# A change to a kernel

A Trainium2 kernel in Tile for eight cores. Each change is traced through the code before it is run; then its result is given, and at the end why.

## The inputs

From the reference program:

~~~python
kernel_name = 'mk_sandwich_d2_jaxref_r8_d471f6'
~~~

The reference program's inputs, by name, type and shape, before any split over the cores:

~~~text
L0_attn_x: bfloat16 [2, 1024, 128]
L0_attn_Wq: bfloat16 [128, 128]
L0_attn_Wk: bfloat16 [128, 128]
L0_attn_Wv: bfloat16 [128, 128]
L0_attn_Wproj: bfloat16 [128, 128]
L0_attn_bproj: bfloat16 [128]
L0_attn_Wpre: bfloat16 [128, 128]
L0_attn_bpre: bfloat16 [128]
L0_attn_pi: bfloat16 [1]
L0_ffn_router_weight: bfloat16 [8, 128]
L0_ffn_ff_pre_act_weight: bfloat16 [8, 512, 128]
L0_ffn_gate_weight: bfloat16 [8, 512, 128]
L0_ffn_ff_post_act_weight: bfloat16 [8, 128, 512]
L1_attn_Wq: bfloat16 [128, 128]
L1_attn_Wk: bfloat16 [32, 128]
L1_attn_Wv: bfloat16 [32, 128]
L1_attn_Wo: bfloat16 [128, 128]
L1_attn_E: bfloat16 [255, 8]
L1_ffn_fc1_A: bfloat16 [32, 128, 64]
L1_ffn_fc1_B: bfloat16 [32, 64, 512]
L1_ffn_fc2_A: bfloat16 [32, 512, 64]
L1_ffn_fc2_B: bfloat16 [32, 64, 128]
L1_ffn_fc1_logits: bfloat16 [32]
L1_ffn_fc2_logits: bfloat16 [32]
~~~

## The kernel

This version passes the check below.

~~~python
import numpy as np
import ml_dtypes
from concourse import mybir
import concourse.bass as bass
AF = mybir.ActivationFunctionType
OP = mybir.AluOpType
AX = mybir.AxisListType
f32 = mybir.dt.float32
bf = mybir.dt.bfloat16
ALL = ("core_a", "core_b", "hbm")
GROUPS = [list(range(8))]
RS8 = float(1.0 / np.sqrt(8.0))
def input_shard_spec():
    return {
        "L0_attn_x": ("core_a", ("core_b", "hbm"), None),
        "L0_ffn_ff_pre_act_weight": (ALL, None, None),
        "L0_ffn_gate_weight": (ALL, None, None),
        "L0_ffn_ff_post_act_weight": (ALL, None, None),
        "L1_ffn_fc1_B": (None, None, ALL),
        "L1_ffn_fc2_A": (None, ALL, None),
    }
def _consts():
    p = np.arange(128)
    cb = np.zeros((128, 144), np.float32)
    cb[:, :128] = np.eye(128)
    cb[:, 128:144] = (p[:, None] // 8) == np.arange(16)[None]
    ce = np.zeros((128, 1024), np.float32)
    v = np.arange(512)
    j = 254 - np.clip(v - 128, 0, 254)
    for half in range(2):
        ce[:, 512 * half:512 * (half + 1)] = (p[:, None] + 128 * half) == j[None]
    pc = np.zeros((8, 128, 8), np.float32)
    for r in range(8):
        qb = r % 4
        pc[r, :, 0] = qb == 0
        pc[r, :, 1] = qb != 0
        pc[r, :, 2] = qb == 3
        pc[r, :, 3] = qb != 3
        for rr in range(1, 4):
            pc[r, :, 4 + rr] = qb + rr >= 4
    return cb.astype(ml_dtypes.bfloat16), ce.astype(ml_dtypes.bfloat16), pc
def kernel(tc, ins, outs):
    nc = tc.nc
    out = outs[0]
    cbn, cen, pcn = _consts()
    cb_d = nc.inline_tensor(cbn, name="cst_bf")
    ce_d = nc.inline_tensor(cen, name="cst_e")
    pc_d = nc.inline_tensor(pcn, name="cst_core")
    idf_d = nc.inline_tensor(np.eye(128, dtype=np.float32), name="cst_idf")
    pid = nc.partition_id()
    qb = pid % 4
    bat = pid // 4
    slots = [None] + [bat * 4 + (qb + rr) % 4 for rr in range(1, 4)]
    with tc.sbuf_pool(name="sb", bufs=1) as sb, tc.psum_pool(name="ps", bufs=1) as ps, \
            tc.tile_pool(name="dr", bufs=1, space=bass.MemoryType.DRAM) as dr:
        def mm(dt=f32):
            n = 512 if dt == f32 else 1024
            return ps.tile([128, n], dt, name="mm", tag="mm", bufs=1)
        def big(dt=f32):
            n = 1024 if dt == f32 else 2048
            return ps.tile([128, n], dt, name="S", tag="S", bufs=3)
        def ob():
            return ps.tile([128, 512], f32, name="O", tag="O", bufs=1)
        def tmp(shape, dt, name, bufs=2):
            return sb.tile(shape, dt, name=name, tag=name, bufs=bufs)
        def gather(dst, src):
            with tc.collective(replica_groups=GROUPS, shared_outs=[dst], sems=1) as cc:
                (recv,) = cc.sems
                inc = cc.remote_dma_broadcast_einops(dst, src, remote_sem=recv, repeat="R p f -> S p R f")
                cc.wait_inc(recv, inc, acquire=[dst])
        X = sb.tile([128, 2, 128], bf, name="X")
        x = ins["L0_attn_x"]
        nc.sync.dma_start(out=X[:], in_=x[0].rearrange("(n p) c -> p n c", p=128))
        cb = sb.tile([128, 144], bf, name="cb")
        nc.scalar.dma_start(out=cb[:], in_=cb_d[:, :])
        ident = cb[:, 0:128]
        msk = cb[:, 128:144]
        W0 = {}
        for k, e in (("Wq", nc.sync), ("Wk", nc.scalar), ("Wpre", nc.sync), ("Wv", nc.scalar)):
            W0[k] = sb.tile([128, 128], bf, name="W0" + k)
            e.dma_start(out=W0[k][:], in_=ins["L0_attn_" + k][:, :])
        bpre_r = sb.tile([1, 128], bf, name="bpre_r")
        nc.sync.dma_start(out=bpre_r[:], in_=ins["L0_attn_bpre"][:].unsqueeze(0))
        pib = sb.tile([128, 1], bf, name="pib")
        nc.sync.dma_start(out=pib[:], in_=ins["L0_attn_pi"][:].partition_broadcast(128))
        EW = sb.tile([128, 3, 4, 128], bf, name="EW")
        for i, k in enumerate(("ff_pre_act_weight", "gate_weight")):
            nc.sync.dma_start(out=EW[:, i], in_=ins["L0_ffn_" + k][0].rearrange("(n p) c -> p n c", p=128))
        nc.sync.dma_start(out=EW[:, 2], in_=ins["L0_ffn_ff_post_act_weight"][0].rearrange("h (n c) -> h n c", n=4))
        W0["Wproj"] = sb.tile([128, 128], bf, name="W0Wproj")
        nc.sync.dma_start(out=W0["Wproj"][:], in_=ins["L0_attn_Wproj"][:, :])
        rw_s = sb.tile([8, 128], bf, name="rw_s")
        nc.sync.dma_start(out=rw_s[:], in_=ins["L0_ffn_router_weight"][:, :])
        pc = sb.tile([128, 8], f32, name="pc")
        nc.sync.dma_start(out=pc[:], in_=pc_d[bass.ds(pid, 1)].rearrange("a p c -> p (a c)"))
        brow = sb.tile([128, 128], bf, name="brow")
        idf = sb.tile([128, 128], f32, name="idf")
        L1w = {k: sb.tile([rows, 128], bf, name="L1" + k) for k, rows in (("Wq", 128), ("Wk", 32), ("Wv", 32), ("Wo", 128))}
        Es = sb.tile([128, 2, 8], bf, name="Es")
        ce = sb.tile([128, 1024], bf, name="ce")
        A1 = sb.tile([128, 32, 64], bf, name="A1")
        B1 = sb.tile([128, 16, 64], bf, name="B1")
        A2 = sb.tile([64, 32, 64], bf, name="A2")
        B2 = sb.tile([128, 16, 128], bf, name="B2")
        lg = sb.tile([128, 2, 32], bf, name="lg")
        def touch(dsts, src):
            for d in dsts:
                nc.gpsimd.tensor_copy(d, src)
        def loads_b(src):
            touch([brow[0:1, 0:1], idf[0:1, 0:1], ce[0:1, 0:1]] + [L1w[k][0:1, 0:1] for k in L1w], src)
            nc.sync.dma_start(out=brow[:], in_=ins["L0_attn_bproj"][:].partition_broadcast(128))
            nc.sync.dma_start(out=idf[:], in_=idf_d[:, :])
            for k in L1w:
                nc.sync.dma_start(out=L1w[k][:], in_=ins["L1_attn_" + k][:, :])
            nc.gpsimd.memset(Es[:], 0.0)
            nc.sync.dma_start(out=Es[:, 0], in_=ins["L1_attn_E"][0:128, :])
            nc.sync.dma_start(out=Es[0:127, 1], in_=ins["L1_attn_E"][128:255, :])
            nc.sync.dma_start(out=ce[:], in_=ce_d[:, :])
        def loads_c(src):
            touch([A1[0:1, 0, 0:1], B1[0:1, 0, 0:1], A2[0:1, 0, 0:1], B2[0:1, 0, 0:1], lg[0:1, 0, 0:1], lg[0:1, 1, 0:1]], src)
            for i in (1, 2):
                nc.sync.dma_start(out=lg[:, i - 1], in_=ins["L1_ffn_fc%d_logits" % i][:].partition_broadcast(128))
            nc.sync.dma_start(out=A1[:], in_=ins["L1_ffn_fc1_A"].rearrange("p i r -> i p r"))
            nc.sync.dma_start(out=B1[:], in_=ins["L1_ffn_fc1_B"].rearrange("(n a) r f -> (a r) n f", a=2))
            nc.sync.dma_start(out=A2[:], in_=ins["L1_ffn_fc2_A"].rearrange("p f r -> f p r"))
            nc.sync.dma_start(out=B2[:], in_=ins["L1_ffn_fc2_B"].rearrange("(n a) r f -> (a r) n f", a=2))
        nhalf = sb.tile([128, 2], f32, name="nhalf")
        nc.gpsimd.memset(nhalf[:], -0.5)
        warm = sb.tile([128, 512], bf, name="warm")
        nc.vector.memset(warm[:], 0.0)
        ones = sb.tile([1, 512], bf, name="ones")
        nc.gpsimd.memset(ones[:], 1.0)
        def rstd(var, n):
            ve = tmp([128, n], f32, "ve%d" % n, 3)
            nc.vector.tensor_scalar(ve[:], var, 1e-5, None, OP.add)
            rs = tmp([128, n], f32, "rs%d" % n, 3)
            nc.gpsimd.tensor_tensor(rs[:], ve[:], nhalf[:, 0:n], OP.pow)
            return rs
        def ln_stats(src):
            st = tmp([128, 6], f32, "st", 3)
            nc.vector.bn_stats(st[:], src)
            mv = tmp([128, 2], f32, "mv", 3)
            nc.vector.bn_aggr(mv[:], st[:])
            return mv[:, 0:1], rstd(mv[:, 1:2], 1)[:]
        def layernorm(dst, src):
            m, r = ln_stats(src)
            nc.vector.tensor_scalar(dst, src, m, r, OP.subtract, OP.mult)
        def ln_res_ln(y, res, x_new, x_ln):
            m, r = ln_stats(y)
            z = tmp([128, 128], f32, "z_res", 3)
            nc.vector.scalar_tensor_tensor(z[:], y, r, res, OP.mult, OP.add)
            layernorm(x_ln, z[:])
            mr = tmp([128, 1], f32, "mr", 3)
            nc.gpsimd.tensor_tensor(mr[:], m, r, OP.mult)
            nc.gpsimd.tensor_scalar(x_new, z[:], mr[:], None, OP.subtract)
        def adv(g, n=1):
            for _ in range(n):
                next(g, None)
        def drain(*gens):
            gens = list(gens)
            while gens:
                for g in list(gens):
                    try:
                        next(g)
                    except StopIteration:
                        gens.remove(g)
        def gseq(*gens):
            for g in gens:
                yield from g
        ET = mybir.EngineType
        ms = tc.manual_schedule(engines={ET.PE})
        ms.__enter__()
        wp = mm()
        for _ in range(9):
            nc.tensor.matmul(wp[:], warm[:, 0:128], warm[:], start=True, stop=True)
        st = sb.tile([128, 2, 6], f32, name="st2")
        mv = sb.tile([128, 2, 2], f32, name="mv2")
        for t in range(2):
            nc.vector.bn_stats(st[:, t], X[:, t])
        for t in range(2):
            nc.vector.bn_aggr(mv[:, t], st[:, t])
        rs2 = rstd(mv[:, :, 1], 2)
        mskf = sb.tile([128, 16], f32, name="mskf")
        nc.vector.tensor_copy(mskf[:], msk)
        xn = sb.tile([128, 2, 128], bf, name="xn")
        for t in range(2):
            nc.vector.tensor_scalar(xn[:, t], X[:, t], mv[:, t, 0:1], rs2[:, t:t + 1], OP.subtract, OP.mult)
        xnT = sb.tile([128, 4, 256], bf, name="xnT")
        p = mm(bf)
        for t in range(2):
            nc.tensor.transpose(p[:, t * 128:(t + 1) * 128], xn[:, t], ident)
        nc.vector.tensor_copy(xnT[:, 0], p[:, 0:256])
        xnA = sb.tile([128, 8, 256], bf, name="xnA")
        gather(xnA[:], xnT[:, 0])
        Va = sb.tile([128, 8, 16, 9], bf, name="Va0")
        nc.gpsimd.memset(Va[:, 0:2], 1.0)
        nc.gpsimd.memset(Va[:, 2:8], 1.0)
        pis = sb.tile([128, 1], f32, name="pis")
        kT = sb.tile([128, 4, 256], bf, name="kT0")
        preT = sb.tile([128, 4, 256], bf, name="preT")
        EL = sb.tile([128, 8, 256], bf, name="EL")
        qz = sb.tile([128, 16, 256], bf, name="qz0")
        qT = sb.tile([128, 256], bf, name="qT0")
        xno = sb.tile([128, 2, 128], f32, name="xno")
        resid = sb.tile([128, 2, 128], f32, name="resid")
        def qzb(quad, qt):
            for h in range(4 * quad, 4 * quad + 4):
                nc.vector.tensor_scalar(qz[:, h, qt * 128:(qt + 1) * 128], qT[:, qt * 128:(qt + 1) * 128], mskf[:, h:h + 1], None, OP.mult)
        def pre_mm(p, r):
            nc.tensor.matmul(p, bpre_r[:], ones[:, 0:256], start=True, stop=False)
            nc.tensor.matmul(p, W0["Wpre"][:], xnT[:, r], start=False, stop=True)
        def pre_act(p):
            th = tmp([128, 256], f32, "th", 2)
            nc.scalar.activation(th[:], p, AF.Tanh, scale=0.5)
            return th
        def pre_dve(p, th, r):
            nc.vector.scalar_tensor_tensor(preT[:, r], th[:], 1.0, p, OP.add, OP.mult)
        def v_mm(p, r):
            for t in range(2):
                nc.tensor.matmul(p[:, t * 128:(t + 1) * 128], xnT[:, r, t * 128:t * 128 + 128], W0["Wv"][:], start=True, stop=True)
        def v_dve(p, r):
            nc.vector.tensor_copy(Va[:, 2 * r:2 * r + 2, :, 0:8].rearrange("p n h d -> p (n h) d"), p[:, 0:256].rearrange("p (n d) -> p n d", d=8))
        def el_mm(p, r):
            for t in range(2):
                nc.tensor.matmul(p[:, t * 256:(t + 1) * 256], preT[:, r, t * 128:(t + 1) * 128], preT[:, 0], start=True, stop=True)
        def el_act(p, r):
            nc.scalar.activation(EL[:, 2 * r:2 * r + 2], p[:].rearrange("p (n q) -> p n q", n=2), AF.Exp, scale=pis[:])
        def rgen(r):
            nc.vector.tensor_copy(xnT[:, r:r + 1], xnA[:, bass.ds(slots[r], 1)])
            p = big()
            nc.tensor.matmul(p[:, 0:256], W0["Wk"][:], xnT[:, r], start=True, stop=True)
            pre_mm(p[:, 512:768], r)
            nc.vector.tensor_copy(kT[:, r], p[:, 0:256])
            yield
            th = pre_act(p[:, 512:768])
            pv = mm()
            v_mm(pv, r)
            yield
            pre_dve(p[:, 512:768], th, r)
            v_dve(pv, r)
            yield
            pe = mm()
            el_mm(pe, r)
            yield
            el_act(pe, r)
        pa = big()
        nc.tensor.matmul(pa[:, 0:256], W0["Wq"][:], xnT[:, 0], start=True, stop=True)
        nc.tensor.matmul(pa[:, 512:768], W0["Wk"][:], xnT[:, 0], start=True, stop=True)
        nc.vector.tensor_scalar(qT[:], pa[:, 0:256], RS8, None, OP.mult)
        nc.scalar.copy(kT[:, 0], pa[:, 512:768])
        pb_ = big()
        pre_mm(pb_[:, 0:256], 0)
        v_mm(pb_[:, 512:768], 0)
        th0 = pre_act(pb_[:, 0:256])
        qzb(0, 0)
        WA = sb.tile([128, 8, 1536], bf, name="WA")
        rwT = sb.tile([128, 8], f32, name="rwT")
        def g_moe_w():
            WT = sb.tile([128, 3, 4, 128], bf, name="WTo")
            p = big(bf)
            for i in range(3):
                for c in range(4):
                    nc.tensor.transpose(p[:, (4 * i + c) * 128:(4 * i + c + 1) * 128], EW[:, i, c], ident)
                yield
                nc.vector.tensor_copy(WT[:, i], p[:, 512 * i:512 * i + 512].rearrange("p (n c) -> p n c", n=4))
            gather(WA[:], WT[:].rearrange("p a n c -> p (a n c)"))
        def g_router_w():
            p = mm(bf)
            nc.tensor.transpose(p[:, 0:8], rw_s[:], ident[0:8, 0:8])
            yield
            nc.vector.tensor_copy(rwT[:], p[:, 0:8])
        W1 = sb.tile([128, 4, 128], bf, name="W1")
        W2 = sb.tile([128, 4, 128], bf, name="W2")
        def g_l1ffn_w():
            wse = []
            for i in range(2):
                mx = sb.tile([128, 1], f32, name="lmx%d" % i)
                nc.vector.reduce_max(mx[:], lg[:, i], AX.X)
                nmx = sb.tile([128, 1], f32, name="lnm%d" % i)
                nc.gpsimd.tensor_scalar(nmx[:], mx[:], -1.0, None, OP.mult)
                yield
                ex = sb.tile([128, 32], f32, name="lex%d" % i)
                sm = sb.tile([128, 1], f32, name="lsm%d" % i)
                nc.scalar.activation(ex[:], lg[:, i], AF.Exp, bias=nmx[:], accum_out=sm[:])
                yield
                rc = sb.tile([128, 1], f32, name="lrc%d" % i)
                nc.vector.reciprocal(rc[:], sm[:])
                w = sb.tile([128, 16], f32, name="lw%d" % i)
                e2 = ex[:].rearrange("p (n a) -> p n a", a=2)
                for a in range(2):
                    s = slice(64 * a, 64 * a + 64)
                    nc.gpsimd.tensor_scalar(w[s, :], e2[s, :, a], rc[s, :], None, OP.mult)
                wse.append(w)
                yield
            A1T = sb.tile([128, 16, 128], bf, name="A1T")
            A2T = sb.tile([128, 16, 64], bf, name="A2T")
            for qr in range(4):
                p = mm(bf)
                for j in range(4):
                    blk = qr * 4 + j
                    nc.tensor.transpose(p[:, j * 128:(j + 1) * 128], A1[:, 2 * blk:2 * blk + 2].rearrange("p a r -> p (a r)"), ident)
                yield
                wb = wse[0][:, qr * 4:qr * 4 + 4].unsqueeze(2).to_broadcast([128, 4, 128])
                nc.vector.tensor_tensor(A1T[:, qr * 4:qr * 4 + 4], p[:, 0:512].rearrange("p (n c) -> p n c", n=4), wb, OP.mult)
                yield
            for qr in range(2):
                p = mm(bf)
                for j in range(8):
                    blk = qr * 8 + j
                    nc.tensor.transpose(p[:, j * 64:(j + 1) * 64], A2[:, 2 * blk:2 * blk + 2].rearrange("p a r -> p (a r)"), ident[0:64, 0:64])
                yield
                wb = wse[1][:, qr * 8:qr * 8 + 8].unsqueeze(2).to_broadcast([128, 8, 64])
                nc.vector.tensor_tensor(A2T[:, qr * 8:qr * 8 + 8], p[:, 0:512].rearrange("p (n c) -> p n c", n=8), wb, OP.mult)
                yield
            W12o = sb.tile([128, 128], bf, name="W12o")
            p = mm()
            for blk in range(16):
                nc.tensor.matmul(p[:, 0:64], A1T[:, blk], B1[:, blk], start=blk == 0, stop=blk == 15)
                if blk == 7:
                    yield
            yield
            nc.vector.tensor_copy(W12o[:, 0:64], p[:, 0:64])
            yield
            p = mm()
            for blk in range(16):
                nc.tensor.matmul(p[:, 0:64], B2[:, blk], A2T[:, blk], start=blk == 0, stop=blk == 15)
                if blk == 7:
                    yield
            yield
            nc.vector.tensor_copy(W12o[:, 64:128], p[:, 0:64])
            W12 = sb.tile([128, 8, 128], bf, name="W12")
            gather(W12[:], W12o[:])
            for _ in range(4):
                yield
            nc.gpsimd.tensor_copy(W1[:].rearrange("p j (a f) -> p (j a) f", a=2), W12[:, :, 0:64])
            W2t = sb.tile([128, 4, 128], bf, name="W2t")
            nc.gpsimd.tensor_copy(W2t[:].rearrange("p j (a f) -> p (j a) f", a=2), W12[:, :, 64:128])
            yield
            yield
            p = mm(bf)
            for j in range(4):
                nc.tensor.transpose(p[:, j * 128:(j + 1) * 128], W2t[:, j], ident)
            yield
            nc.vector.tensor_copy(W2[:], p[:, 0:512].rearrange("p (n c) -> p n c", n=4))
        WT1 = {"Wk": sb.tile([128, 4, 32], bf, name="L1Tk"), "Wqp": sb.tile([128, 4, 4, 8], bf, name="L1Tqp"),
               "Wqr": sb.tile([128, 16, 16, 8], bf, name="L1Tqr"), "Wv": sb.tile([128, 32], bf, name="L1Tv"),
               "Wo": sb.tile([128, 128], bf, name="L1To")}
        T = sb.tile([128, 496], bf, name="T")
        Tm = sb.tile([128, 240], bf, name="Tm")
        Tp = sb.tile([128, 240], bf, name="Tp")
        efar = sb.tile([128, 4], f32, name="efar")
        def g_l1attn_T():
            p = mm()
            for half in range(2):
                nc.tensor.matmul(p[0:8, :], Es[:, half], ce[:, 512 * half:512 * (half + 1)], start=half == 0, stop=half == 1)
            yield
            exs = sb.tile([8, 512], bf, name="exs")
            nc.vector.tensor_copy(exs[:], p[0:8, :])
            exd = dr.tile([8, 512], bf, name="exd")
            nc.sync.dma_start(out=exd[:], in_=exs[:])
            for i in range(16):
                nc.sync.dma_start(out=T[8 * i:8 * i + 8, :], in_=exd[:, 15 - i:15 - i + 496])
        def g_l1attn_E():
            ef = sb.tile([128, 4], f32, name="ef")
            nc.gpsimd.tensor_copy(ef[:, 0:1], T[:, 495:496])
            nc.gpsimd.tensor_copy(ef[:, 1:2], T[:, 0:1])
            t0 = sb.tile([128, 2], f32, name="t0")
            nc.gpsimd.tensor_tensor(t0[:, 0:1], ef[:, 0:1], pc[:, 0:1], OP.mult)
            nc.gpsimd.tensor_tensor(t0[:, 1:2], ef[:, 1:2], pc[:, 2:3], OP.mult)
            nc.gpsimd.tensor_scalar(Tm[:], T[:, 0:240], pc[:, 1:2], t0[:, 0:1], OP.mult, OP.add)
            nc.gpsimd.tensor_scalar(Tp[:], T[:, 256:496], pc[:, 3:4], t0[:, 1:2], OP.mult, OP.add)
            df = sb.tile([128, 1], f32, name="df")
            nc.gpsimd.tensor_tensor(df[:], ef[:, 1:2], ef[:, 0:1], OP.subtract)
            nc.gpsimd.tensor_scalar(efar[:], pc[:, 4:8], df[:], ef[:, 0:1], OP.mult, OP.add)
            yield
        def g_l1attn_w():
            for k, n in (("Wq", 128), ("Wk", 32), ("Wv", 32), ("Wo", 128)):
                p = ps.tile([128, 1024], bf, name="O", tag="O", bufs=1)
                nc.tensor.transpose(p[:, 0:n], L1w[k][:], ident[0:n, 0:n])
                yield
                if k == "Wk":
                    nc.vector.tensor_copy(WT1[k][:], p[:, 0:32].unsqueeze(1).to_broadcast([128, 4, 32]))
                elif k == "Wq":
                    t = sb.tile([128, 128], bf, name="L1Tq")
                    nc.vector.tensor_scalar(t[:], p[:, 0:n], RS8, None, OP.mult)
                    t2 = WT1["Wqp"]
                    nc.gpsimd.tensor_copy(t2[:], t[:].rearrange("p (g a d) -> p a g d", g=4, a=4))
                    for a in range(4):
                        nc.gpsimd.tensor_copy(WT1["Wqr"][:, 4 * a:4 * a + 4], t2[:, a].unsqueeze(2).to_broadcast([128, 4, 16, 8]))
                else:
                    nc.vector.tensor_copy(WT1[k][:], p[:, 0:n])
                yield
        def run_steps(steps, fa={}, fm={}, fb={}, late=0):
            n = len(steps)
            Ss, Ps, due = {}, {}, {}
            Oc = {}
            def qk(i):
                q = steps[i]
                S = ps.tile([128, 2, 4, 128], f32, name="S", tag="S", bufs=3)
                qt, quad = q["qt"], q["quad"]
                for u, kt in enumerate(q["pr"]):
                    nb = q["near"](qt, kt) if q["near"] else None
                    nc.tensor.matmul(S[:, u], q["lhs"](qt, kt), q["qz"][:, 4 * quad:4 * quad + 4, qt * 128:(qt + 1) * 128],
                                     start=True, stop=True)
                    if nb is not None:
                        nb(S[:, u], quad)
                Ss[i] = S
            def av(i):
                q = steps[i]
                qt, quad = q["qt"], q["quad"]
                if q["first"]:
                    if qt in q["before"]:
                        q["before"][qt](Oc.get(qt - 1))
                    Oc[qt] = ob()[:, 0:144].rearrange("p (h d) -> p h d", d=9)
                P = Ps.pop(i)
                for u, kt in enumerate(q["pr"]):
                    for hq in range(4):
                        h = 4 * quad + hq
                        nc.tensor.matmul(Oc[qt][:, h], P[:, u, hq], q["v"](kt, h), start=q["first"] and u == 0 and hq == 0,
                                         stop=q["last"] and u == 1 and hq == 3, skip_group_check=True)
            nq = [0]
            def upto(k):
                while nq[0] <= min(k, n - 1):
                    qk(nq[0])
                    nq[0] += 1
            upto(0 if late else 1)
            for i in range(n):
                for f in fa.get(i, ()):
                    f()
                if i >= late:
                    upto(i + 2)
                q = steps[i]
                P = tmp([128, 2, 4, 128], bf, "P", 5)
                nc.scalar.activation(P[:], Ss.pop(i)[:], AF.Exp)
                for f in fm.get(i, ()):
                    f()
                if i < late:
                    upto(i + 1)
                if q["EL"] is not None:
                    P2 = tmp([128, 2, 4, 128], bf, "P2", 5)
                    e = q["EL"][:, q["pr"][0]:q["pr"][0] + 2, q["qt"] * 128:(q["qt"] + 1) * 128]
                    (nc.gpsimd if q["pool"] else nc.vector).tensor_tensor(P2[:], P[:], e.unsqueeze(2).to_broadcast([128, 2, 4, 128]), OP.mult)
                    P = P2
                Ps[i] = P
                due.setdefault(i + (3 if q["pool"] else 1), []).append(i)
                for j in due.pop(i, ()):
                    av(j)
                for f in fb.get(i, ()):
                    f()
            for k in sorted(due):
                for j in due[k]:
                    av(j)
            return Oc
        x1 = sb.tile([128, 2, 128], f32, name="x1")
        x1lT = sb.tile([128, 2, 128], bf, name="x1lT")
        gw = sb.tile([128, 2, 8], f32, name="gw")
        gwh = sb.tile([128, 2, 8], f32, name="gwh")
        def l0_norm(O):
            on = tmp([128, 16, 8], bf, "on")
            rec = tmp([128, 16], f32, "rec")
            nc.vector.reciprocal(rec[:], O[:, :, 8])
            nc.vector.tensor_tensor(on[:], O[:, :, 0:8], rec[:].unsqueeze(2).to_broadcast([128, 16, 8]), OP.mult)
            return on
        def g_ln_res_ln(y, res, x_new, x_ln):
            st = tmp([128, 6], f32, "st4", 4)
            nc.vector.bn_stats(st[:], y)
            mv = tmp([128, 2], f32, "mv4", 4)
            nc.vector.bn_aggr(mv[:], st[:])
            r = rstd(mv[:, 1:2], 1)[:]
            yield
            z = tmp([128, 128], f32, "z_res", 3)
            nc.vector.scalar_tensor_tensor(z[:], y, r, res, OP.mult, OP.add)
            st2 = tmp([128, 6], f32, "st4", 4)
            nc.vector.bn_stats(st2[:], z[:])
            mv2 = tmp([128, 2], f32, "mv4", 4)
            nc.vector.bn_aggr(mv2[:], st2[:])
            r2 = rstd(mv2[:, 1:2], 1)[:]
            mr = tmp([128, 1], f32, "mr", 3)
            nc.gpsimd.tensor_tensor(mr[:], mv[:, 0:1], r, OP.mult)
            nc.gpsimd.tensor_scalar(x_new, z[:], mr[:], None, OP.subtract)
            yield
            nc.vector.tensor_scalar(x_ln, z[:], mv2[:, 0:1], r2, OP.subtract, OP.mult)
        def g_l0_post(qt, on):
            p = mm(bf)
            nc.tensor.transpose(p[:, 0:128], on[:].rearrange("p h d -> p (h d)"), ident)
            yield
            onT = tmp([128, 128], bf, "onT")
            nc.vector.tensor_copy(onT[:], p[:, 0:128])
            yield
            p = mm()
            nc.tensor.matmul(p[:, 0:128], onT[:], W0["Wproj"][:], start=True, stop=True)
            yield
            y = tmp([128, 128], f32, "y")
            nc.vector.tensor_tensor(y[:], p[:, 0:128], resid[:, qt], OP.add)
            xl = tmp([128, 128], f32, "xl")
            yield from g_ln_res_ln(y[:], X[:, qt], x1[:, qt], xl[:])
            yield
            p = mm()
            nc.tensor.transpose(p[:, 0:128], xl[:], idf[:])
            yield
            xlT = tmp([128, 128], f32, "xlT")
            nc.vector.tensor_copy(xlT[:], p[:, 0:128])
            nc.vector.tensor_copy(x1lT[:, qt], p[:, 0:128])
            yield
            p = mm()
            nc.tensor.matmul(p[:, 0:8], xlT[:], rwT[:], start=True, stop=True)
            yield
            l = tmp([128, 8], f32, "l")
            nc.vector.tensor_copy(l[:], p[:, 0:8])
            t8 = tmp([128, 8], f32, "t8")
            nc.vector.max(t8[:], l[:])
            t9 = tmp([128, 8], f32, "t9")
            nc.vector.memset(t9[:], -3.0e38)
            nc.vector.tensor_copy(t9[:, 0:2], t8[:, 0:2])
            nb = tmp([128, 1], f32, "nb")
            nc.vector.tensor_scalar(nb[:], t8[:, 0:1], t8[:, 1:2], -0.5, OP.add, OP.mult)
            t = tmp([128, 8], f32, "tr")
            nc.scalar.activation(t[:], l[:], AF.Tanh, bias=nb[:])
            z = tmp([128, 8], f32, "z")
            nc.vector.match_replace(z[:], t9[:], l[:], -3.1e38)
            sel = tmp([128, 8], f32, "sel")
            nc.vector.tensor_tensor(sel[:], z[:], l[:], OP.not_equal)
            nc.vector.scalar_tensor_tensor(gwh[:, qt], t[:], 1.0, sel[:], OP.add, OP.mult)
            nc.vector.tensor_scalar(gwh[:, qt], gwh[:, qt], 0.25, None, OP.mult)
            nc.vector.tensor_scalar(gw[:, qt], gwh[:, qt], 2.0, None, OP.mult)
        acc = sb.tile([128, 2, 128], f32, name="acc")
        def g_expert(qt, e, silu):
            w = WA[:, e].rearrange("p (a n c) -> p a n c", a=3, n=4)
            P = big()
            pg, pp = P[:, 0:512], P[:, 512:1024]
            for c in range(4):
                nc.tensor.matmul(pg[:, c * 128:(c + 1) * 128], w[:, 1, c], x1lT[:, qt], start=True, stop=True)
            for c in range(4):
                nc.tensor.matmul(pp[:, c * 128:(c + 1) * 128], w[:, 0, c], x1lT[:, qt], start=True, stop=True)
            t = tmp([128, 512], f32, "tg", 3)
            h = tmp([128, 512], bf, "hg", 3)
            if silu:
                nc.scalar.activation(t[:], pg, AF.Silu)
                yield
                nc.vector.tensor_tensor(h[:], pp, t[:], OP.mult)
            else:
                yield
                nc.scalar.activation(t[:], pg, AF.Tanh, scale=0.5)
                yield
                u = tmp([128, 512], f32, "ug", 2)
                nc.vector.scalar_tensor_tensor(u[:], t[:], 1.0, pg, OP.add, OP.mult)
                nc.vector.tensor_tensor(h[:], pp, u[:], OP.mult)
            yield
            po = P[:, 0:128]
            for c in range(4):
                nc.tensor.matmul(po, h[:, c * 128:(c + 1) * 128], w[:, 2, c], start=c == 0, stop=c == 3)
            yield
            g = (gw if silu else gwh)[:, qt, e:e + 1]
            if e == 0:
                nc.vector.tensor_scalar(acc[:, qt], po, g, None, OP.mult)
            else:
                nc.vector.scalar_tensor_tensor(acc[:, qt], po, g, acc[:, qt], OP.mult, OP.add)
        def g_pipe(gens, lag):
            live = []
            gens = list(gens)
            k = 0
            while gens or live:
                if gens and k % lag == 0:
                    live.append(gens.pop(0))
                for g in list(live):
                    try:
                        next(g)
                    except StopIteration:
                        live.remove(g)
                k += 1
                yield
        ons = {}
        def mkstep0(i):
            qt, j = i // 16, i % 16
            pr, quad = j // 4, j % 4
            return dict(qt=qt, quad=quad, pr=(2 * pr, 2 * pr + 1), near=None, qz=qz, EL=EL,
                        lhs=lambda q_, kt: kT[:, kt // 2, (kt % 2) * 128:(kt % 2) * 128 + 128],
                        v=lambda kt, h: Va[:, kt, h], first=j == 0, last=j == 15,
                        before={1: lambda O: ons.__setitem__(0, l0_norm(O))},
                        pool=(j % 3 == 1 and 3 < j <= 12))
        def f_start():
            nc.vector.tensor_scalar(pis[:], pib[:], float(0.25 / np.sqrt(128.0)), None, OP.mult)
            pre_dve(pb_[:, 0:256], th0, 0)
            pe = mm()
            el_mm(pe, 0)
            el_act(pe, 0)
            v_dve(pb_[:, 512:768], 0)
        rg = {r: rgen(r) for r in range(1, 4)}
        gm = g_moe_w()
        gT = g_l1attn_T()
        gE = g_l1attn_E()
        post0 = None
        def A(g, n=1):
            return lambda: adv(g, n)
        def f_resid():
            for t in range(2):
                nc.gpsimd.tensor_scalar(xno[:, t], X[:, t], mv[:, t, 0:1], rs2[:, t:t + 1], OP.subtract, OP.mult)
            nc.gpsimd.tensor_tensor(resid[:], xno[:], brow[:].unsqueeze(1).to_broadcast([128, 2, 128]), OP.add)
        hold = {}
        def f_post0():
            hold["p0"] = g_l0_post(0, ons[0])
        def P0(n):
            return lambda: adv(hold["p0"], n)
        NF = 3
        ex0 = g_pipe([g_expert(0, e, False) for e in range(NF)], 4)
        c0 = gseq(rg[1], rg[2], rg[3], g_router_w(), gT)
        fa = {2: [A(c0)], 3: [A(c0)], 4: [A(c0, 2)], 5: [A(c0)], 6: [A(c0)], 7: [A(c0, 2)],
              9: [A(c0)], 10: [A(c0)], 11: [A(c0, 2)]}
        fm = {0: [f_start, lambda: qzb(1, 0)], 1: [lambda: qzb(2, 0)], 2: [lambda: qzb(3, 0)],
              4: [A(c0)], 8: [A(c0)], 12: [A(c0)]}
        fb = {2: [lambda: loads_b(xnT[0:1, 1, 0:1])], 9: [f_resid], 12: [lambda: loads_c(WA[0:1, 0, 0:1])]}
        for sidx in (3, 4, 5, 6, 7):
            fb.setdefault(sidx, []).append(A(gm))
        for qd in range(4):
            fb.setdefault(10 + qd, []).append(lambda qd=qd: qzb(qd, 1))
        for i in (13, 14, 15, 16):
            fb.setdefault(i, []).append(A(c0, 1))
        fb.setdefault(17, []).append(f_post0)
        fb[17].append(P0(1))
        for i in range(18, 25):
            fb.setdefault(i, []).append(P0(2))
        for i in range(24, 32):
            fb.setdefault(i, []).append(A(ex0))
        Oc = run_steps([mkstep0(i) for i in range(32)], fa, fm, fb, late=3)
        on1 = l0_norm(Oc[1])
        drain(hold["p0"])
        gw_ = g_l1attn_w()
        drain(gseq(g_l0_post(1, on1)), gseq(ex0, g_pipe([g_expert(0, e, True) for e in range(NF, 8)], 1)), gseq(gE, gw_))
        x2 = sb.tile([128, 2, 128], f32, name="x2")
        x2l = sb.tile([128, 2, 128], bf, name="x2l")
        x2T = sb.tile([128, 2, 128], bf, name="x2T")
        KVr = sb.tile([128, 4, 328], bf, name="KVr")
        KV = KVr[:, 0]
        nc.gpsimd.memset(KV[:, 256:328], 1.0)
        qz1 = sb.tile([128, 16, 256], bf, name="qz1")
        Qbd = sb.tile([128, 16, 256], bf, name="Qbd")
        def g_l1_in(qt):
            yield from g_ln_res_ln(acc[:, qt], x1[:, qt], x2[:, qt], x2l[:, qt])
            yield
            p = mm(bf)
            nc.tensor.transpose(p[:, 0:128], x2l[:, qt], ident)
            yield
            nc.vector.tensor_copy(x2T[:, qt], p[:, 0:128])
            yield
            p = mm()
            nc.tensor.matmul(p[:, 0:128], WT1["Wk"][:].rearrange("p a n -> p (a n)"), x2T[:, qt], start=True, stop=True)
            nc.tensor.matmul(p[:, 128:160], x2T[:, qt], WT1["Wv"][:], start=True, stop=True)
            yield
            nc.vector.tensor_copy(KV[:, qt * 128:qt * 128 + 128], p[:, 0:128])
            nc.vector.tensor_copy(KV[:, 256 + 36 * qt:292 + 36 * qt].rearrange("p (n d) -> p n d", d=9)[:, :, 0:8], p[:, 128:160].rearrange("p (n d) -> p n d", d=8))
        def g_l1_q(qt, alloc, eng):
            sl = slice(qt * 128, qt * 128 + 128)
            p = alloc()
            nc.tensor.matmul(p[:, 0:128], WT1["Wqp"][:].rearrange("p a g d -> p (a g d)"), x2T[:, qt], start=True, stop=True)
            yield
            qT1 = tmp([128, 128], bf, "qT1")
            nc.vector.tensor_copy(qT1[:], p[:, 0:128])
            for quad in range(4):
                for h in range(4 * quad, 4 * quad + 4):
                    nc.vector.tensor_scalar(qz1[:, h, sl], qT1[:], mskf[:, h:h + 1], None, OP.mult)
                p = alloc()
                for j in range(4):
                    nc.tensor.matmul(p[:, j * 128:(j + 1) * 128], WT1["Wqr"][:, 4 * quad + j].rearrange("p i d -> p (i d)"), x2T[:, qt], start=True, stop=True)
                yield
                nc.vector.tensor_tensor(Qbd[:, 4 * quad:4 * quad + 4, sl].rearrange("p h (g i) -> p h g i", i=16),
                                        p[:, 0:512].rearrange("p (h g i) -> p h g i", h=4, i=16),
                                        msk.unsqueeze(1).unsqueeze(1).to_broadcast([128, 4, 8, 16]), OP.mult)
        drain(g_pipe([g_expert(1, e, True) for e in range(8)], 1), g_l1_in(0))
        nc.scalar.activation(tmp([128, 1], f32, "dume")[:], nhalf[:, 0:1], AF.Exp)
        lq0 = g_l1_q(0, ob, None)
        gl = g_l1_in(1)
        drain(gl, lq0)
        KVa = sb.tile([128, 8, 328], bf, name="KVa")
        gather(KVa[:], KV)
        nearset = {0: {7: -1, 0: 0, 1: 1}, 1: {0: 0, 1: 1, 2: 2}}
        def near1(qt, kt):
            if kt not in nearset[qt]:
                return None
            r = nearset[qt][kt]
            def emit(Sk, quad):
                for gl in range(8):
                    gq = 8 * qt + gl
                    off = 128 * r - 16 * gq
                    if r == -1:
                        w = Tm[:, off + 240:off + 368]
                    elif r == 2:
                        w = Tp[:, off - 16:off + 112]
                    else:
                        w = T[:, off + 240:off + 368]
                    nc.tensor.matmul(Sk[:, :, gl * 16:(gl + 1) * 16], w, Qbd[:, 4 * quad:4 * quad + 4, gq * 16:(gq + 1) * 16],
                                     start=False, stop=True, skip_group_check=True)
            return emit
        kfar = sb.tile([128, 4, 256], bf, name="kfar")
        def lhs1(qt, kt):
            src = KVr if kt in nearset[qt] else kfar
            return src[:, kt // 2, (kt % 2) * 128:(kt % 2) * 128 + 128]
        def l1_norm(O):
            on = tmp([128, 4, 4, 8], bf, "on1")
            rec = tmp([128, 16], f32, "rec")
            nc.vector.reciprocal(rec[:], O[:, :, 8])
            nc.vector.tensor_tensor(on[:].rearrange("p g a d -> p a g d"), O[:, :, 0:8].rearrange("p (a g) d -> p a g d", a=4),
                                    rec[:].rearrange("p (a g) -> p a g", a=4).unsqueeze(3).to_broadcast([128, 4, 4, 8]), OP.mult)
            return on
        x3 = sb.tile([128, 2, 128], f32, name="x3")
        x3T = sb.tile([128, 2, 128], bf, name="x3T")
        def g_l1_post(qt, on, alloc):
            p = alloc(bf)
            nc.tensor.transpose(p[:, 0:128], on[:].rearrange("p g a d -> p (g a d)"), ident)
            yield
            onT = tmp([128, 128], bf, "onT")
            nc.vector.tensor_copy(onT[:], p[:, 0:128])
            yield
            p = alloc()
            nc.tensor.matmul(p[:, 0:128], onT[:], WT1["Wo"][:], start=True, stop=True)
            yield
            y = tmp([128, 128], f32, "y")
            nc.vector.tensor_copy(y[:], p[:, 0:128])
            xl = tmp([128, 128], bf, "xl3")
            yield from g_ln_res_ln(y[:], x2[:, qt], x3[:, qt], xl[:])
            yield
            p = alloc(bf)
            nc.tensor.transpose(p[:, 0:128], xl[:], ident)
            yield
            nc.vector.tensor_copy(x3T[:, qt], p[:, 0:128])
        seq = [[(0, q) for q in range(4)] + [(r, q) for q in range(4) for r in (1, 3, 2)],
               [(r, q) for q in range(4) for r in (0, 2, 1, 3)]]
        def mkstep1(i):
            qt, j = i // 16, i % 16
            pr, quad = seq[qt][j]
            return dict(qt=qt, quad=quad, pr=(2 * pr, 2 * pr + 1), near=near1, qz=qz1, EL=None, lhs=lhs1,
                        v=lambda kt, h: KVr[:, kt // 2, 256 + 36 * (kt % 2) + 9 * (h % 4):256 + 36 * (kt % 2) + 9 * (h % 4) + 9],
                        first=j == 0, last=j == 15, before={1: lambda O: ons.__setitem__(2, l1_norm(O))}, pool=False)
        def f_remote(rr):
            nc.vector.tensor_copy(KVr[:, rr:rr + 1], KVa[:, bass.ds(slots[rr], 1)])
            nc.vector.tensor_scalar(kfar[:, rr], KVr[:, rr, 0:256], efar[:, rr:rr + 1], None, OP.add)
        lq1 = g_l1_q(1, mm, None)
        gf = g_l1ffn_w()
        def f_post2():
            hold["p2"] = g_l1_post(0, ons[2], mm)
        fa = {2: [lambda: f_remote(1), lambda: f_remote(3), lambda: f_remote(2)]}
        fb = {}
        for i in range(5, 11):
            fb.setdefault(i, []).append(A(lq1))
        for i in range(11, 26):
            fb.setdefault(i, []).append(A(gf, 3))
        fb.setdefault(26, []).append(f_post2)
        for i in range(26, 32):
            fb.setdefault(i, []).append(lambda: adv(hold["p2"], 2))
        Oc = run_steps([mkstep1(i) for i in range(32)], fa, {}, fb)
        on1 = l1_norm(Oc[1])
        drain(hold["p2"])
        xo = sb.tile([128, 2, 128], bf, name="xo")
        ov = out.rearrange("b t c -> (b t) c").rearrange("(r n p) c -> n p r c", p=128, n=2)
        xall = sb.tile([128, 2, 8, 128], bf, name="xall")
        def g_ffn(qt):
            hT = tmp([128, 4, 128], bf, "hT")
            p = big()
            for j in range(4):
                nc.tensor.matmul(p[:, j * 128:(j + 1) * 128], W1[:, j], x3T[:, qt], start=True, stop=True)
            yield
            nc.scalar.activation(hT[:], p[:, 0:512].rearrange("p (n q) -> p n q", n=4), AF.Gelu_apprx_tanh)
            yield
            p = big()
            for c in range(4):
                nc.tensor.matmul(p[:, 0:128], hT[:, c], W2[:, c], start=c == 0, stop=c == 3)
            yield
            m, r = ln_stats(p[:, 0:128])
            yield
            yn = tmp([128, 128], f32, "yn")
            nc.vector.tensor_scalar(yn[:], p[:, 0:128], m, r, OP.subtract, OP.mult)
            nc.vector.tensor_tensor(xo[:, qt], yn[:], x3[:, qt], OP.add)
            yield
            gather(xall[:, qt], xo[:, qt])
            (nc.sync if qt == 0 else nc.scalar).dma_start(out=ov[qt], in_=xall[:, qt])
        def g_tail():
            yield from g_l1_post(1, on1, big)
            yield
            yield from g_ffn(1)
        drain(g_tail(), gseq(gf, g_ffn(0)))
        ms.__exit__(None, None, None)
~~~

## The check

Each version is built for the chip and then run in the instruction-level simulator with its race detector on. The run must end, and the outputs must be finite and agree with the reference within bounds. A version can fail by a data race, a semaphore race, a deadlock, NaN or inf, wrong values, a read of memory that it has not written, or a refusal by the build. The simulator fills memory that was never written with NaN and refuses most reads of bytes that still belong to an earlier tile. Tile gives a tile its slot at its first write; tiles of one tag take their slots in the order in which the code first writes them, while other ready work may be reordered; a deadlock over slots is found when the kernel is built.

## Change 1, to the kernel above

~~~diff
--- before.py
+++ after.py
@@ -168,7 +168,7 @@
             for g in gens:
                 yield from g
         ET = mybir.EngineType
-        ms = tc.manual_schedule(engines={ET.PE})
+        ms = tc.manual_schedule(engines={ET.PE, ET.DVE})
         ms.__enter__()
         wp = mm()
         for _ in range(9):
~~~

### Trace

1. One hunk. `engines={ET.PE}` becomes `engines={ET.PE, ET.DVE}` in `tc.manual_schedule`. From `ms.__enter__()` to `ms.__exit__`, Vector instructions take code order too. No buffer, bank, tag, shape or index changes. The tags that could now matter are `mm` (1 slot), `O` (1), `S` (3), `P` and `P2` (5), and the small `tmp` rings.

2. Values and ordering. Dependencies still come from the tile accesses, and code order is the order from which they are derived. Scalar, Pool and DMA issue remain free. Could fixing Vector order remove a wait? No line that makes a wait is altered, so the race question closes. What remains is a cycle: a TensorE write waits for a slot that only a later Vector read frees, while that read sits behind a Vector instruction needing later TensorE work.

3. `mm`, one slot. `rgen` writes `pv = mm()` on one advance and `v_dve(pv, r)` reads it on the next. `pe = mm()` follows, read by `el_act`. For r=1: `pv` at i=3, read at i=4, `pe` at i=4, read in `fm[4]`. For r=3: `pv` in `fm[8]`, read at 9, `pe` at 10, read at 11; the router tile and then the `g_l1attn_T` tile come at 11, the latter read in `fm[12]`. `g_l0_post` begins at 17. Each read precedes the next write in code, so there is no inversion.

4. `S` at the start. `pa`, `pb_` and S0 fill three slots. `f_start` in `fm[0]` reads `pb_` through `pre_dve` and `v_dve` before `upto(1)` and `upto(2)`. S1 can take the slot of `pa`, whose reads are earlier, and S2 that of `pb_`. Closed.

5. `S` at i=2..4, the crowded stretch. The tag order is p1 (`rgen(1)`, i=2), S3, S4, S5, `g_moe_w`'s tile G (`fb[3]`), S6, p2 (`fm[4]`), S7. At S5 the slots hold p1, S3, S4; `exp(3)` or `pre_dve(p1)` frees one. At G they hold p1, S4, S5; `exp(4)` or the same `pre_dve` frees one. S6 then has a slot. At p2 they hold G, S5, S6. Here the release lies later in code: `exp(5)`.

6. Does `exp(5)` depend on Vector work behind p2? The Vector copy `kT[:, r]` of r=2 waits for p2 and would block everything behind it. `exp(5)` is a Scalar instruction, unpinned, reading S5, which TensorE wrote before p2. Its `P` tile is the sixth, needing `mul(0)`, far ahead of that copy. No cycle.

7. S7 at i=5: slots hold G, p2, S6. `exp(6)` frees S6, and its `P` needs `mul(1)`, long past. Reading p2 and the last G copy come at i=6, but neither is needed. At i=6 `pre_dve` on p2 precedes S8. At i=7, p3 and S9 again need only exps. `P2(9)` needs an early `av`; `av(4)`, delayed by `pool` to i=7, already precedes it.

8. Steps 24..31: an expert tile holds one slot, and `upto(i + 2)` needs `exp(i)`, on Scalar. With lag 4, e0's `acc` read runs before e1's first matmul at k=4.

9. Experts at lag 1: four stages, three slots. In one round the oldest does its `acc` read, then po, then h, and only then the newest calls `big()`. At most three are live, with the release earlier in code. `tg` and `hg`, three deep, release likewise.

10. `O`: `l0_norm` reads the old tile in `before[1]` before the new first `av`; `g_l1attn_w` and `lq0` use it one tile at a time. In layer 1, `lq1` ends at i=10 and `gf` (30 yields against 45 advances) before `p2` starts at 26, all on `mm` in turn. There S(i+2) needs only `exp(i-1)`. `f_remote` precedes the `upto(4)` that reads its slots.

11. Final drain: `g_tail` holds one `S` tile at a time and `g_ffn(0)` at most one unread. `rs1`, three deep, has at most r, r2 and one from `ln_stats`. The gathers are written before their Vector readers on every core.

12. Forecast: no cycle found. The riskiest place is p2 in `fm[4]`, closed by `nc.scalar.activation(P[:], Ss.pop(i)[:], AF.Exp)` being free to run ahead. Unseen builder behaviour leaves a small doubt.

Verdict before the run: it passes the check (chance of passing: 85 in 100).

### Result

The version passed the check.

## Why change 1 passed

A near version deadlocked:

~~~text
concourse.bass_interp.DeadlockException: Deadlock detected!
Tile S_361 (needed by I-362, InstMatmult from kernel.py::231) is waiting for a slot of tag 'S' (without tag= or offset=, a tile's tag is its name) of pool 'ps' (bufs=3); all of that tag's slots are held by S_328, S_344, S_354.
If the tiles on a line above must be live at the same time, raise bufs= for their tag or give some of them another tag.
Core 0, ins I-363, InstMatmult from kernel.py::210 deadlocked waiting for instruction I-362, InstMatmult from kernel.py::231 to start in instruction I-363
[cut]
~~~

From that version to this one:

~~~diff
--- before.py
+++ after.py
@@ -169,5 +169,5 @@
                 yield from g
         ET = mybir.EngineType
-        ms = tc.manual_schedule(engines={ET.PE, ET.Activation})
+        ms = tc.manual_schedule(engines={ET.PE, ET.DVE})
         ms.__enter__()
         wp = mm()
~~~

The rule, from the code and the message: with three `S` slots, a pinned TensorE write must not need a release that itself stands behind work on that write.

The tightest place is `rgen(2)` in `fm[4]`. Its `p = big()` comes when all three slots are held by S5, S6 and the `g_moe_w` tile. The last copy of the `g_moe_w` tile comes in `fb[6]`, after transposes queued behind `rgen(2)` on pinned TensorE. S6 is read by `exp(6)`, later than `exp(5)`. Only `exp(5)`, `nc.scalar.activation(P[:], Ss.pop(i)[:], AF.Exp)`, can free a slot.

In code, `pre_act` of `rgen(2)` (`fa[5]`) stands before `exp(5)` and reads the tile that is still waiting. The near version pinned `ET.Activation`, so `exp(5)` stayed behind it and the cycle closed. Its message fits: `S_361`, needed by I-362, waits on `S_328`, `S_344`, `S_354`, and I-363 waits behind I-362. The message does not name the tiles; likely they are S5, the `g_moe_w` tile and S6.

The passing version leaves ScalarE free, so `exp(5)` runs first. Its `P` slot needs only step 0's multiply, earlier in Vector order than the blocked `kT[:, r]` copy. That line order keeps the Vector pin harmless there.

On a chip. No chip run of this version is shown, and a pass in the simulator leaves that open.

The trace in hindsight. Step 6 decided it: it asked whether `exp(5)` depends on Vector work behind p2, and closed it by `exp(5)` being an unpinned ScalarE instruction whose `P` slot needs only `mul(0)`. Step 5 had found the full slots, G, S5 and S6, which is likely the set in the near version's message.

No step's finding is false, but step 5 leaves one release unsaid. After G, S6 needs both `pre_dve(p1)` and `exp(4)`, and `exp(4)` stands after `upto(6)` in code, so p2 is not the first place whose release lies later; ScalarE being free covers S6 too. Recounted: `lq1` has 5 yields for 6 advances, `gf` 30 yields for 45 advances, `av(4)` is due at 7, ahead of `P2(9)`.

The pass settles, for the simulator, the doubt left in step 12 about builder behaviour.

To carry over. When an engine is added to a manual schedule, take each point where a small tag is full and check that the releasing read does not stand, on a pinned engine, behind an instruction that needs the waiting tile.
